# A change to a kernel

A Trainium2 kernel in raw Bass. Each change is traced through the code before it is run; then its result is given, and at the end why.

## The inputs

The reference program's inputs, by name, type and shape:

~~~text
x: float32 [4, 512, 128]
ctx_512: float32 [4, 77, 64]
g_xattn: float32 [4]
g_ffn: float32 [4]
L0_xattn_Wq: float32 [128, 128]
L0_xattn_bq: float32 [128]
L0_xattn_Wk: float32 [64, 128]
L0_xattn_bk: float32 [128]
L0_xattn_Wv: float32 [64, 128]
L0_xattn_bv: float32 [128]
L0_xattn_Wo: float32 [128, 128]
L0_xattn_bo: float32 [128]
L0_ffn_w1: float32 [512, 128]
L0_ffn_b1: float32 [512]
L0_ffn_w2: float32 [128, 512]
L0_ffn_b2: float32 [128]
L0_ffn_gamma: float32 [128]
L0_ffn_beta: float32 [128]
L1_xattn_ln1_g: float32 [128]
L1_xattn_ln1_b: float32 [128]
L1_xattn_ln2_g: float32 [128]
L1_xattn_ln2_b: float32 [128]
L1_xattn_a1_wq: float32 [16, 128, 32]
L1_xattn_a1_wk: float32 [16, 128, 32]
L1_xattn_a1_wv: float32 [16, 128, 32]
L1_xattn_a1_li1_w: float32 [512, 128]
L1_xattn_a1_li1_b: float32 [128]
L1_xattn_a1_lnx_g: float32 [128]
L1_xattn_a1_lnx_b: float32 [128]
L1_xattn_a1_lny_g: float32 [128]
L1_xattn_a1_lny_b: float32 [128]
L1_xattn_a1_ln3_g: float32 [128]
L1_xattn_a1_ln3_b: float32 [128]
L1_xattn_a1_li2_w: float32 [128, 512]
L1_xattn_a1_li2_b: float32 [512]
L1_xattn_a1_li3_w: float32 [512, 128]
L1_xattn_a1_li3_b: float32 [128]
L1_xattn_a2_wq: float32 [16, 128, 32]
L1_xattn_a2_wk: float32 [16, 64, 32]
L1_xattn_a2_wv: float32 [16, 64, 32]
L1_xattn_a2_li1_w: float32 [512, 128]
L1_xattn_a2_li1_b: float32 [128]
L1_xattn_a2_lnx_g: float32 [128]
L1_xattn_a2_lnx_b: float32 [128]
L1_xattn_a2_lny_g: float32 [64]
L1_xattn_a2_lny_b: float32 [64]
L1_xattn_a2_ln3_g: float32 [128]
L1_xattn_a2_ln3_b: float32 [128]
L1_xattn_a2_li2_w: float32 [128, 512]
L1_xattn_a2_li2_b: float32 [512]
L1_xattn_a2_li3_w: float32 [512, 128]
L1_xattn_a2_li3_b: float32 [128]
L1_ffn_Wq: float32 [16, 8, 128]
L1_ffn_bq: float32 [16, 8]
L1_ffn_Wk: float32 [16, 8, 128]
L1_ffn_bk: float32 [16, 8]
L1_ffn_Wv: float32 [16, 8, 128]
L1_ffn_bv: float32 [16, 8]
L1_ffn_We: float32 [8, 128, 128]
L1_ffn_be: float32 [8, 128]
L1_ffn_Wsw: float32 [8, 128]
L1_ffn_bsw: float32 [8]
L1_ffn_gamma: float32 [128]
L1_ffn_beta: float32 [128]
L2_xattn_Wq: float32 [128, 128]
L2_xattn_bq: float32 [128]
L2_xattn_Wk: float32 [64, 128]
L2_xattn_bk: float32 [128]
L2_xattn_Wv: float32 [64, 128]
L2_xattn_bv: float32 [128]
L2_ffn_rW1: float32 [128, 256]
L2_ffn_rb1: float32 [256]
L2_ffn_rW2: float32 [256, 4]
L2_ffn_rb2: float32 [4]
L2_ffn_We1: float32 [4, 128, 512]
L2_ffn_be1: float32 [4, 512]
L2_ffn_We2: float32 [4, 512, 128]
L2_ffn_be2: float32 [4, 128]
L3_xattn_Wq: float32 [128, 128]
L3_xattn_Wkv: float32 [256, 64]
L3_xattn_Wo: float32 [128, 128]
L3_ffn_Wqkv: float32 [384, 128]
L3_ffn_bqkv: float32 [384]
L3_ffn_Wo: float32 [128, 128]
L3_ffn_bo: float32 [128]
L3_ffn_g1: float32 [128]
L3_ffn_be1: float32 [128]
L3_ffn_g2: float32 [128]
L3_ffn_be2: float32 [128]
L3_ffn_Wg: float32 [8, 128]
L3_ffn_W1: float32 [8, 128, 512]
L3_ffn_b1: float32 [8, 512]
L3_ffn_W2: float32 [8, 512, 128]
L3_ffn_b2: float32 [8, 128]
~~~

## The kernel

This version passes the check below. Parts that the changes do not touch are left out, as marked.

~~~python
from contextlib import ExitStack
import concourse.bass as bass
import numpy as np
from concourse import mybir
F32 = mybir.dt.float32
BF16 = mybir.dt.bfloat16
ALU = mybir.AluOpType
ACT = mybir.ActivationFunctionType
AX = mybir.AxisListType
B, S, D = 4, 512, 128
C, KC = 64, 77
HEADS = 16
HID = 512
NT = S // 128
SLOTS = 2
# ... lines 16 to 61 left out
GROUPS = {
# ... lines 63 to 84 left out
    def did(self, *name):
        self.n += 1
        if name:
            self.table[name] = self.n
        return self.sem, 1
# ... lines 90 to 94 left out
def program(nc, xT, ctxT, const, packs, l2w, w1, w2, out, tables):
    ctx = ExitStack()
    with ctx:
        def sb(name, shape, dt=F32):
            return ctx.enter_context(nc.sbuf_tensor(name, shape, dt))
        def sem(name):
            return ctx.enter_context(nc.semaphore(name))
        ps = ctx.enter_context(nc.psum_tensor("ps", [128, 8, 512], F32))
        PSB = [ps[:, b, :] for b in range(8)]
        def lin(u):
            return PSB[u]
        def scb(i):
            return PSB[2 + i]
# ... lines 108 to 110 left out
        cst = sb("cst", [128, ncst])
        K, at = {}, 0
# ... lines 113 to 115 left out
        W = {}
        wt = {}
        for g, items in GROUPS.items():
            wt[g] = sb("w_" + g, [128, sum(c for _, _, c in items)])
            at = 0
            W[g] = {}
            for name, rows, cols in items:
                W[g][name] = wt[g][0:rows, at:at + cols]
                at += cols
        identb = sb("identb", [128, 128], BF16)
        w1q = sb("w1q", [128, 512], BF16)
        w2q = sb("w2q", [128, 4, 128], BF16)
        gate = sb("gate", [128, 8])
        wabs = sb("wabs", [128, 4])
        xall = sb("xall", [128, B * S])
        call = sb("call", [64, B * KC])
        cnorm = sb("cnorm", [64, B * KC])
        xs = sb("xs", [128, SLOTS, S])
        xn = sb("xn", [128, SLOTS, S])
        sq = sb("sq", [128, SLOTS, S])
        rs = sb("rs", [128, SLOTS, S])
        x1 = sb("x1", [128, SLOTS, S])
        x2 = sb("x2", [128, SLOTS, S])
        cs = sb("cs", [64, SLOTS, KC])
        cn = sb("cn", [64, SLOTS, KC])
        qT = sb("qT", [128, SLOTS, 4, S])
        kt = sb("kt", [128, SLOTS, 4, KC])
        spare = sb("spare", [128, 768])
        part = sb("part", [128, SLOTS, S])
        vx = sb("vx", [KC, SLOTS, 512])
        big = sb("big", [128, HEADS, S])
        pt = sb("pt", [128, 4, 1024])
        pp = sb("pp", [128, 2, 4, S])
        vt = sb("vt", [128, NT, 512])
        small = sb("small", [128, SLOTS, 336])
        base = sb("base", [128, E1])
# ... lines 152 to 157 stand in the diff
        l2e = pt[:].rearrange("p a b -> p (a b)")[:, 0:2 * E2 * 512]
        hid = [big[:, 4 * u:4 * u + 4, :] for u in range(SLOTS)]
        flat = pt[:].rearrange("p a b -> p (a b)")
        groups = range((TILES + 3) // 4)
        by_expert = nc.dram_tensor("by_expert", (TILES * 128, ROW), F32, kind="Internal").ap()
# ... lines 163 to 165 left out
        loaded = {g: sem("loaded_" + g) for g in ["const", "x", "ctx", "w2", *GROUPS]}
# ... lines 167 to 180 left out
        TENSOR = Steps(sem("tensor_steps"), tables[0])
        SCALAR = Steps(sem("scalar_steps"), tables[1])
        VECTOR = Steps(sem("vector_steps"), tables[2])
# ... lines 184 to 186 left out
        U = range(SLOTS)
# ... lines 188 to 207 left out
        def rbank(x):
            return PSB[2 + x % 4] if x < 20 else scb(x % 3)
# ... lines 210 to 251 left out
        def cplace(dh, kind, u, a=0):
# ... lines 253 to 370 left out
        def _(sp):
            sp.dma_start(cst[:], const).then_inc(loaded["const"], 16)
            sp.dma_start(call[:], ctxT).then_inc(loaded["ctx"], 16)
            sp.dma_start(wt["l0"][:], packs["l0"]).then_inc(loaded["l0"], 16)
            sp.dma_start(xall[:], xT).then_inc(loaded["x"], 16)
            for g in ("l3", "l1", "l1f", "l2"):
                sp.dma_start(wt[g][:], packs[g]).then_inc(loaded[g], 16)
# ... lines 378 to 383 left out
            sp.dma_start(pp[:].rearrange("p a b s -> p (a b) s"), w2).then_inc(loaded["w2"], 16)
# ... lines 385 to 414 left out
        def _(pool):
# ... lines 416 to 452 left out
            with pool.Fori(0, TURNS) as t:
                pool.wait_ge(loaded["l0"], 16)
                pool.tensor_tensor(value_bias[:], K["ident"], W["l0"]["bv"].to_broadcast([128, 128]), ALU.mult)\
                    .then_inc(*POOL.did("l0x", "bias"))
                ones_beside("l0x", None)
# ... lines 458 to 460 left out
                ones_beside("l3x", "l2x y")
# ... lines 462 to 464 left out
            for i in range(B):
# ... lines 466 to 469 left out
                for j in (2, 3):
                    ins = pool.tensor_tensor(prods(i, j), qT[:, 0, i, :], keyed(j), ALU.mult)
# ... lines 472 to 487 left out
        def _(pe):
# ... lines 489 to 492 left out
            def norm(tag, src, ready, behind, late=0):
                for u in U:
                    pe.wait_ge(*ready(u))
                    pe.matmul(lin(u), K["centre"], src(u), start=True, stop=True).then_inc(*TENSOR.did(tag, "c", u))
# ... lines 497 to 502 stand in the diff
                if late:
                    pe.wait_ge(*VECTOR[tag, "n", 0])
                    unread(scb(0), late)
            def cross(tag, dh):
                def free(x):
                    h = cbefore(dh, x)
# ... lines 509 to 513 left out
                        pe.wait_ge(*SCALAR[tag, "exp", h[1], h[2]])
                def rowscores(u, a):
                    i, hf = a // 2, a % 2
                    x = cplace(dh, "R", u, a)
                    free(x)
# ... lines 519 to 524 stand in the diff
                        if dh == 8:
                            mm = pe.matmul(PSB[cbank(x) + b][:, 0:4 * KC], qT[at, u, 0, 128 * i:128 * i + 128],
                                           kt[at, u].rearrange("p k t -> p (k t)"), start=True, stop=True,
                                           tile_position=(32 * c, 0))
                        else:
                            mm = pe.matmul(PSB[cbank(x) + b][:, 0:4 * KC], qT[:, u, c, 128 * i:128 * i + 128],
                                           apart(u)[:, c], start=True, stop=True)
                    mm.then_inc(*TENSOR.did(tag, "R", u, a))
                def turned(u):
                    x = cplace(dh, "turned", u)
# ... lines 535 to 540 left out
                def colscore(u, a, b, less):
                    k, c = a // 2, 2 * (a % 2) + b
                    x = cplace(dh, "T", u, a)
# ... lines 544 to 549 left out
                    query = shift[at, u, :] if less else qT[at, u, 0 if dh == 8 else k, :]
# ... lines 551 to 563 left out
                def sums(u, k):
                    if dh == 8:
# ... lines 566 to 573 left out
                def values(u, k):
                    if dh == 8:
# ... lines 576 to 580 left out
                    for c in range(4):
                        at = 128 * k + 32 * c
                        mm = pe.matmul(PSB[k // 2 if dh == 8 else 0][32 * c:32 * c + 32, :], vx[:, u, at:at + 32],
                                       cprob(u, k)[:, c, :], start=dh == 32 or k % 2 == 0, stop=dh == 32 or k % 2 == 1,
# ... lines 585 to 864 left out
            def linear(tag, w, src, ready, rows=None):
                for u in U:
                    for r in ready(u):
                        pe.wait_ge(*r)
                    pe.matmul(lin(u), w, src(u), start=True, stop=True).then_inc(*TENSOR.did(tag, u))
# ... lines 870 to 878 left out
            def reduce4(tag, w, src, ready):
                for u in U:
                    for r in ready(u):
                        pe.wait_ge(*r)
                    for c in range(4):
                        mm = pe.matmul(lin(u), w[:, 128 * c:128 * c + 128], src(u)[:, c, :], start=c == 0, stop=c == 3)
                    mm.then_inc(*TENSOR.did(tag, u))
            def context_kv(tag, wk, wv, src, dh):
                for u in U:
                    for g in range(4 if dh == 32 else 1):
                        pe.matmul(scb(2 * u)[:, KC * g:KC * g + KC], wk[:, 128 * g:128 * g + 128], src[:, u, :],
                                  start=True, stop=True)
                    nv = 512 if dh == 32 else 128
                    mm = pe.matmul(scb(2 * u + 1)[0:KC, 0:nv], src[:, u, :], wv[:, 0:nv], start=True, stop=tag != "l0x")
                    if tag == "l0x":
                        if u == 0:
                            pe.wait_ge(*POOL["l0x", "bias"])
                        mm = pe.matmul(scb(2 * u + 1)[0:KC, 0:nv], K["ones"][:, 0:KC], value_bias[:], start=False, stop=True)
# ... lines 897 to 907 left out
            def experts(tag, E, W1, W2, src):
                def up(n):
                    e, u = n // 2, n % 2
                    for c in range(4):
                        if n:
                            pe.wait_ge(*SCALAR[tag + " act", (n - 1) // 2, (n - 1) % 2, c])
                        mm = pe.matmul(scb(c), W1(e)[:, 128 * c:128 * c + 128], src(u), start=True, stop=True)
# ... lines 915 to 919 left out
                def down(n):
# ... lines 921 to 924 left out
                    for c in range(4):
                        mm = pe.matmul(lin(u), W2(e)[:, 128 * c:128 * c + 128], hid[u][:, c, :], start=c == 0,
# ... lines 927 to 935 left out
            pe.wait_ge(loaded["const"], 16)
            for a in (0, 1):
                pe.wait_ge(*VECTOR["wabs", a])
                pe.matmul(lin(0)[:, a:a + 1], K["ones"], wabs[:, a:a + 1], start=True, stop=True)\
                    .then_inc(*TENSOR.did("wsum", a))
            pe.wait_ge(loaded["ctx"], 16)
            NC = B * KC
            pe.matmul(lin(1)[0:64, 0:NC], K["centre64"][0:64, :], call[:], start=True, stop=True)\
                .then_inc(*TENSOR.did("ctx c"))
# ... lines 945 to 960 stand in the diff
                        mm = pe.transpose(aux(u)[:, 128 * i:128 * i + 128], xs[:, u, 128 * i:128 * i + 128], ident)
                    mm.then_inc(*TENSOR.did("l0f xt", u))
                unread(scb(3), 6)
                pe.wait_ge(*VECTOR["l0f a", "offset"])
                unread(scb(3), 6)
                pe.wait_ge(*VECTOR["l0f inverse", 50, 0])
                unread(scb(3), 6)
                for u in U:
                    if u:
                        unread(scb(3), 6)
# ... lines 971 to 975 left out
                for u in U:
                    pe.wait_ge(*(VECTOR if u else SCALAR)["l0f xq", u])
                    for i in range(4):
                        if u:
                            pe.wait_ge(*VECTOR["l0f h", 0, i])
                        pe.matmul(scb(i), xq(u)[:, 128 * i:128 * i + 128], w1q[:], start=True, stop=True)\
                            .then_inc(*TENSOR.did("l0f h", u, i))
                def turned2(u, i):
                    sbb = scb(i).bitcast(BF16)
# ... lines 985 to 988 left out
                def second(u, i):
                    for c in range(4):
                        mm = pe.matmul(lin(u)[:, 128 * i:128 * i + 128], xq2(u)[:, c, 128 * i:128 * i + 128],
# ... lines 992 to 1014 left out
                norm("l1o", lambda u: xs[:, u, :], lambda u: VECTOR["l0f res", u], 5)
                norm("l1b", lambda u: x1[:, u, :], lambda u: VECTOR["l1 x1", u], 5, 3)
                w = W["l1"]
                pe.wait_ge(loaded["l1"], 16)
                def project(group):
                    for n in group:
# ... lines 1021 to 1023 left out
                        elif n == 2:
                            pe.wait_ge(*SCALAR["l1b", "rs", 1])
# ... lines 1026 to 1055 left out
                pe.wait_ge(loaded["l1f"], 16)
                for u in U:
                    pe.wait_ge(*VECTOR["l1f", "n", u])
                    pe.matmul(PSB[6 * u], w["Wq"], x1[:, u, :], start=True, stop=True).then_inc(*TENSOR.did("l1f q", u))
# ... lines 1060 to 1098 left out
                def expert(n):
                    u, e = n // E1, n % E1
                    pe.wait_ge(*VECTOR["l1f only", n])
                    mm = pe.matmul(lin(u), w["We"][:, 128 * e:128 * e + 128], only(n), start=e == 0, stop=False)
                    if e == E1 - 1:
                        pe.wait_ge(*SCALAR["l1f hotT wide", u])
                        mm = pe.matmul(lin(u), w["be"][0:E1, :], cwT(u, E1), start=False, stop=True)
# ... lines 1106 to 1130 left out
                    if n in (9, 14):
                        gates(n // 14, False)
                norm("l1g", lambda u: x2[:, u, :], lambda u: VECTOR["l1f x2", u], 0)
                w = W["l2"]
                pe.wait_ge(loaded["l2"], 16)
# ... lines 1136 to 1142 stand in the diff
                    for i in range(4):
                        mm = pe.matmul(scb(u)[:, KC * i:KC * i + KC], qT[:, u, 0, 128 * i:128 * i + 128],
                                       kt[:, u, 0, :], start=True, stop=True)
                    mm.then_inc(*TENSOR.did("l2x S", u))
                unread(lin(0), 6)
                for u in U:
                    pe.wait_ge(*VECTOR["l2x nrm", u])
                    for i in range(4):
                        mm = pe.transpose(aux(u)[0:KC, 128 * i:128 * i + 128], pX(u)[:, 0, i, :], ident)
                    mm.then_inc(*TENSOR.did("l2x T", u))
                for u in U:
                    pe.wait_ge(*SCALAR["l2x ev", u])
                    pe.matmul(lin(u), vx[:, u, 0:128], sq[0:KC, u, :], start=True, stop=True)\
                        .then_inc(*TENSOR.did("l2x y", u))
                pe.transpose(scb(3)[0:E2, 0:128], w["be2"], ident).then_inc(*TENSOR.did("l2f b2"))
                norm("l2f", lambda u: xs[:, u, :], lambda u: VECTOR["l2x res", u], 4)
                for u in U:
# ... lines 1160 to 1162 left out
                    for c in range(2):
                        mm = pe.matmul(scb(2 * u + c), w["rW1"][:, 128 * c:128 * c + 128], xn[:, u, :], start=True,
# ... lines 1165 to 1177 left out
                def up(n):
                    e, u = n // 2, n % 2
                    for c in range(4):
                        if n:
                            pe.wait_ge(*SCALAR["l2f act", n - 1, c])
                        pe.matmul(scb(c), l2e[:, 512 * e + 128 * c:512 * e + 128 * c + 128], xn[:, u, :], start=True,
# ... lines 1184 to 1186 left out
                def down(n):
# ... lines 1188 to 1192 left out
                    for i in range(4):
                        for c in range(4):
                            mm = pe.matmul(lin(u)[:, 128 * i:128 * i + 128], hid[u][:, c, 128 * i:128 * i + 128],
# ... lines 1196 to 1209 left out
                    for i in range(4):
                        mm = pe.matmul(aux(u)[:, 128 * i:128 * i + 128], x2[:, u, 128 * i:128 * i + 128], ident, start=False,
                                       stop=True, skip_group_check=True)
                    mm.then_inc(*TENSOR.did("l2f sum", u))
                w = W["l3"]
# ... lines 1215 to 1221 stand in the diff
                end_turn(pe, TENSOR, t + 2)
            w = W["l3"]
            for b in range(B):
                pe.matmul(PSB[b], K["centre"], x_of(b), start=True, stop=True).then_inc(*TENSOR.did("l3f c", b))
            for b in range(B):
                pe.wait_ge(*SCALAR["l3f sq", b])
                pe.matmul(PSB[4 + b], K["mean"], squares(b), start=True, stop=True).then_inc(*TENSOR.did("l3f v", b))
            for n, (kind, b) in enumerate(QKV):
                if n < 4:
                    pe.wait_ge(*SCALAR["l3f rs", n])
# ... lines 1232 to 1274 left out
            def centred2(i):
# ... lines 1276 to 1278 left out
                pe.matmul(PSB[3], K["centre"], zs(i), start=True, stop=True).then_inc(*TENSOR.did("l3g c", i))
# ... lines 1280 to 1314 left out
            pe.wait_ge(loaded["w2"], 16)
# ... lines 1316 to 1364 left out
            def centred(n):
                pe.wait_ge(*VECTOR["z", n])
                pe.matmul(PSB[n], K["centre"], zs(n), start=True, stop=True).then_inc(*TENSOR.did("l3h c", n))
# ... lines 1368 to 1378 left out
        def _(act):
# ... lines 1380 to 1385 left out
            def norm(tag, twice=False):
                for u in U:
                    act.wait_ge(*TENSOR[tag, "c", u])
                    A(sq[:, u, :], lin(u), ACT.Square).then_inc(*SCALAR.did(tag, "sq", u))
                for u in U:
                    act.wait_ge(*TENSOR[tag, "v", u])
                    A(rs[:, u, :], aux(u), ACT.Ln, bias=K["eps twice"] if twice else eps,
                      scale=1.0 + EPS if twice else 1.0).then_inc(*SCALAR.did())
                    act.wait_ge(*SCALAR.last())
                    A(rs[:, u, :], rs[:, u, :], ACT.Exp, scale=-0.5).then_inc(*SCALAR.did(tag, "rs", u))
            def cross(tag, dh):
# ... lines 1397 to 1421 left out
                def share(u):
                    act.wait_ge(*TENSOR[tag, "shares", u])
                    A(rs[:, u, :], PSB[cbank(34 + u)], ACT.Ln).then_inc(*SCALAR.did(tag, "log", u))
                def inverse(u):
                    act.wait_ge(*SCALAR[tag, "log", u])
                    A(rs[:, u, :], rs[:, u, :], ACT.Exp, scale=-1.0).then_inc(*SCALAR.did(tag, "inv", u))
# ... lines 1428 to 1455 left out
            def attend():
# ... lines 1457 to 1462 left out
                for m in range(34):
# ... lines 1464 to 1471 left out
                    if m >= 5 and m % 4 == 1:
                        Q = (m - 5) // 4
                        act.wait_ge(*TENSOR["a1", "AV", 4 * Q + 3])
                        A(qT[:, Q // 4, Q % 4, :], PSB[0], ACT.Identity).then_inc(*SCALAR.did("a1", "o", Q))
                    if m >= 4 and m % 4 == 0:
# ... lines 1477 to 1480 left out
                        A(sq[:, Q % 2, :], PSB[1], ACT.Identity).then_inc(*SCALAR.did("a1", "den", Q))
            def attend_past():
                for u in U:
                    act.wait_ge(*TENSOR["l1f", "suffix", u])
                    A(sq[:, u, :], PSB[5 - 5 * u], ACT.Identity).then_inc(*SCALAR.did("l1f", "suffix", u))
                for m in range(34):
# ... lines 1487 to 1494 left out
                    if m >= 9 and m % 8 == 1:
                        r = (m - 9) // 8
                        act.wait_ge(*TENSOR["l1f", "AV", 8 * r + 7])
                        A(kept_sums(r), PSB[0], ACT.Identity).then_inc(*SCALAR.did("l1f", "kept", r))
# ... lines 1499 to 1510 left out
            def mlp(tag, b2):
                gelu_set()
                for u in U:
                    for c in range(4):
                        act.wait_ge(*TENSOR[tag + " h", u, c])
                        A(hid[u][:, c, :], scb(c), ACT.Gelu, bias=b2[:, c:c + 1])\
                            .then_inc(*SCALAR.did(tag + " gelu", u, c))
                exp_set()
            def experts(tag, E, b1, func):
                for n in range(2 * E):
# ... lines 1521 to 1523 left out
                    for c in range(4):
                        act.wait_ge(*TENSOR[tag + " up", e, u, c])
                        A(hid[u][:, c, :], scb(c), func, bias=b1[:, 4 * e + c:4 * e + c + 1])\
# ... lines 1527 to 1530 left out
                    A(sq[:, u, :], aux(u), ACT.Identity).then_inc(*SCALAR.did(tag + " rep", e, u))
# ... lines 1532 to 1539 left out
            act.wait_ge(loaded["const"], 16)
            NC = B * KC
            act.wait_ge(*TENSOR["ctx c"])
            A(sq[0:64, 0, 0:NC], lin(1)[0:64, 0:NC], ACT.Square).then_inc(*SCALAR.did("ctx sq"))
            act.wait_ge(*TENSOR["ctx v"])
# ... lines 1545 to 1550 stand in the diff
            with act.Fori(0, TURNS) as t:
# ... lines 1552 to 1557 stand in the diff
                    ins = A(xn[:, 1, 128 * i:128 * i + 128], aux(1)[:, 128 * i:128 * i + 128], ACT.Identity,
                            bias=sm(1, 40 + i, 1), scale=sm(1, 44 + i, 1))
                ins.then_inc(*SCALAR.did("l0f a", "n", 1))
                act.wait_ge(*VECTOR["l0f rounded", 50, 0])
                A(tq(0), xn[:, 0, :], ACT.Identity, bias=K["unmagic"]).then_inc(*SCALAR.did("l0f q1", 0))
                gelu_set()
                act.wait_ge(*TENSOR["l0f q1T", 0])
                A(xq(0), aux(0).bitcast(BF16)[:, 0:512], ACT.Identity).then_inc(*SCALAR.did("l0f xq", 0))
# ... lines 1566 to 1570 left out
                for i in range(4):
                    ins = A(hid[0][:, i, :], hid[0][:, i, :], ACT.Identity, bias=K["magic"], scale=sm(0, 64 + i, 1))
                ins.then_inc(*SCALAR.did("l0f rounded", 0))
                act.wait_ge(*SCALAR["l0f rounded", 0])
                A(tq2(0), hid[0].rearrange("p c s -> p (c s)"), ACT.Identity, bias=K["unmagic"]).then_inc(*SCALAR.did("l0f q2", 0))
                for i in range(4):
                    act.wait_ge(*TENSOR["l0f q2T", 0, i])
                    A(xq2(0)[:, :, 128 * i:128 * i + 128], scb(i).bitcast(BF16)[:, 0:512].rearrange("p (c s) -> p c s", c=4),
                      ACT.Identity).then_inc(*SCALAR.did("l0f xq2", 0, i))
                norm("l1o", True)
                norm("l1b")
                for n, (kind, u, c) in enumerate(MADE):
                    act.wait_ge(*TENSOR["a1 made", n])
                    to = qT[:, u, c, :] if kind == "q" else keyT(u, c) if kind == "k" else vals(u, c)
                    A(to, made_bank(n), ACT.Identity, scale=32 ** -0.5 if kind == "q" else 1.0)\
                        .then_inc(*SCALAR.did("a1 made", n))
                attend()
                act.wait_ge(loaded["l1"], 16)
                norm("a1n3")
                mlp("a1m", W["l1"]["a1_li2_b"])
                norm("l1c")
                norm("l1d")
                cross("a2", 32)
                norm("a2n3")
                mlp("a2m", W["l1"]["a2_li2_b"])
                norm("l1f")
                for u in U:
                    act.wait_ge(*TENSOR["l1f k", u])
                    act.wait_ge(*VECTOR["l1f biases"])
                    for k in range(4):
                        ins = A(keyT(u, k), PSB[2 + 5 * u], ACT.Identity, bias=bkm[:, k:k + 1], scale=K["part"][:, k:k + 1])
                    ins.then_inc(*SCALAR.did("l1f k", u))
                act.wait_ge(*TENSOR["l1f q", 1])
                for k in range(4):
                    ins = A(qT[:, 1, k, :], PSB[6], ACT.Identity, bias=bqm[:, k:k + 1], scale=part_scaled[:, k:k + 1])
                ins.then_inc(*SCALAR.did("l1f q", 1))
                attend_past()
                for u in U:
                    act.wait_ge(*TENSOR["l1f hotT", u])
                    turned = PSB[(1, 2)[u]].bitcast(BF16)[0:E1, 0:512]
                    A(hotT(u), turned, ACT.Identity).then_inc(*SCALAR.did("l1f hotT", u))
                    A(cwT(u, E1), turned, ACT.Identity).then_inc(*SCALAR.did("l1f hotT wide", u))
# ... lines 1613 to 1616 left out
                for u in U:
                    act.wait_ge(*TENSOR["l1f kept", u])
                    A(sq[:, u, :], aux(u), ACT.Identity).then_inc(*SCALAR.did("l1f kept", u))
                norm("l1g")
                norm("l2x")
                for u in U:
                    act.wait_ge(*VECTOR["l2x sub", u])
                    A(pX(u)[:, 0], pX(u)[:, 0], ACT.Exp).then_inc(*SCALAR.did("l2x exp", u))
                for u in U:
                    act.wait_ge(*TENSOR["l2x T", u])
                    A(sq[0:KC, u, :], aux(u)[0:KC, :], ACT.Identity).then_inc(*SCALAR.did("l2x ev", u))
                act.wait_ge(loaded["l2"], 16)
# ... lines 1629 to 1659 left out
            for b in range(B):
# ... lines 1661 to 1663 left out
                A(rstds(b), rstds(b), ACT.Exp, scale=-0.5).then_inc(*SCALAR.did("l3f rs", b))
            for b in range(B):
                act.wait_ge(*TENSOR["l3f qkv", "v", b])
                A(valued(b), qkv_bank(8 + b), ACT.Identity, bias=W["l3"]["bqkv"][:, 2:3]).then_inc(*SCALAR.did("l3f value", b))
            def scores_out(i):
# ... lines 1669 to 1671 left out
                A(scores, PSB[0], ACT.Identity).then_inc(*SCALAR.did("l3f scores", i))
# ... lines 1673 to 1675 left out
            def shares_out(i):
# ... lines 1677 to 1679 left out
                A(shares_t, PSB[1], ACT.Identity).then_inc(*SCALAR.did("l3f shares", i))
            def norm2(i):
# ... lines 1682 to 1686 left out
                A(rstds(i), rstds(i), ACT.Exp, scale=-0.5).then_inc(*SCALAR.did("l3g rs", i))
# ... lines 1688 to 1699 left out
            for n in range(B):
                act.wait_ge(*TENSOR["moe tokens", n])
                whole = 4 if n < 3 else 3
                A(flat[:, 2048 + ROW * 4 * n:2048 + ROW * (4 * n + whole)].rearrange("p (t r) -> p t r", r=ROW)[:, :, 0:128],
                  PSB[n][:, 0:128 * whole].rearrange("p (t r) -> p t r", r=128), ACT.Identity)\
                    .then_inc(*SCALAR.did("moe tokens", n))
            A(tokens(15)[:, 0:128], PSB[3][:, 384:512], ACT.Identity).then_inc(*SCALAR.did("moe token tile"))
# ... lines 1707 to 1715 left out
            for n in range(B):
# ... lines 1717 to 1721 left out
                A(rstds(n), rstds(n), ACT.Exp, scale=-0.5).then_inc(*SCALAR.did("l3h rs", n))
        @block.vector
        def _(v):
            def chain(ins):
                ins.then_inc(*VECTOR.did())
                v.wait_ge(*VECTOR.last())
            def norm(tag, dst, then=lambda u: None):
                for u in U:
# ... lines 1730 to 1735 stand in the diff
            def residual(tag, u, y, g, bias=None):
                if bias is not None:
                    chain(v.tensor_scalar(xn[:, u, :], y, bias, None, ALU.add))
                    y = xn[:, u, :]
                v.scalar_tensor_tensor(xs[:, u, :], y, gate[:, g:g + 1], xs[:, u, :], ALU.mult, ALU.add)\
                    .then_inc(*VECTOR.did(tag, u))
            def context_kv(tag, bk, dh):
                for u in U:
                    v.wait_ge(*TENSOR[tag, "kv", u])
                    keys, vals = scb(2 * u), scb(2 * u + 1)
                    if dh == 32:
# ... lines 1747 to 1751 left out
                    elif tag == "l2x":
# ... lines 1753 to 1765 left out
            def cross(tag, dh):
                def maxima(u, a):
                    i, hf = a // 2, a % 2
                    b = cbank(cplace(dh, "R", u, a))
                    v.wait_ge(*TENSOR[tag, "R", u, a])
                    top = tops(u)[:, i, 2 * hf:2 * hf + 2, :] if dh == 8 else \
# ... lines 1772 to 1781 left out
                def over(u, k):
                    v.wait_ge(*TENSOR[tag, "AV", u, k])
                    v.wait_ge(*SCALAR[tag, "inv", u, k])
                    v.tensor_tensor(qT[:, u, k, :], PSB[0], inverses(u, k), ALU.mult).then_inc(*VECTOR.did(tag, "O", u, k))
# ... lines 1786 to 1794 left out
                def divided(u):
                    v.wait_ge(*SCALAR[tag, "inv", u])
                    v.wait_ge(*VECTOR[tag, "joined", u, 1])
                    v.tensor_tensor(xn[:, u, :], part[:, u, :], rs[:, u, :], ALU.mult).then_inc(*VECTOR.did(tag, "o", u))
# ... lines 1799 to 1815 left out
            def attend(residual_of):
# ... lines 1817 to 1832 left out
                def inverse(Q, lo, hi):
                    v.wait_ge(*SCALAR["a1", "den", Q])
                    ins = v.reciprocal(rs[:, Q % 2, lo:hi], sq[:, Q % 2, lo:hi])
                    if hi == S:
# ... lines 1837 to 1840 left out
                        v.tensor_tensor(own, own, rs[:, Q % 2, :], ALU.mult).then_inc(*VECTOR.did("a1", "O", Q // 4, Q % 4))
# ... lines 1842 to 1950 left out
            def experts(tag, E, b2, acc):
                for n in range(2 * E):
# ... lines 1953 to 1959 left out
                    else:
                        t = part[:, u, :]
                        chain(v.scalar_tensor_tensor(t, lin(u), b2[:, e:e + 1], sq[:, u, :], ALU.add, ALU.mult))
                        v.tensor_tensor(a, a, t, ALU.add).then_inc(*VECTOR.did(tag + " out", e, u))
            def token_norm(tag, src):
                for u in U:
                    for i in range(4):
                        ins = v.bn_stats(sm(u, 6 * i, 6), src(u)[:, 128 * i:128 * i + 128])
# ... lines 1968 to 1972 left out
                for i in range(4):
                    last = v.tensor_scalar(xn[:, 0, 128 * i:128 * i + 128], src(0)[:, 128 * i:128 * i + 128],
# ... lines 1975 to 1979 left out
            def quantise(name, u, src, dst, mw, at):
                am, inv = sm(u, at, 4), sm(u, at + 4, 4)
                chain(v.tensor_reduce(am, src, AX.X, ALU.max, apply_absolute_value=True))
# ... lines 1983 to 1990 left out
                for i in range(4):
                    last = v.tensor_scalar(src[:, i, :], src[:, i, :], inv[:, i:i + 1], MAGIC, ALU.mult, ALU.add)
                last.then_inc(*VECTOR.did("l0f rounded", at, u))
                if u:
                    v.wait_ge(*VECTOR["l0f rounded", at, u])
                    v.tensor_scalar(dst, src, MAGIC, None, ALU.subtract).then_inc(*VECTOR.did(name, u))
            v.wait_ge(loaded["const"], 16)
            v.tensor_copy(identb[:], K["ident"])
            v.wait_ge(loaded["l0"], 16)
            for a, w in enumerate((W["l0"]["w1T"], W["l0"]["w2T"])):
# ... lines 2001 to 2003 left out
            chain(v.tensor_scalar(wabs[:, 0:2], lin(0)[:, 0:2], 1.0 / (D * HID), EPS, ALU.mult, ALU.max))
            chain(v.reciprocal(wabs[:, 2:4], wabs[:, 0:2]))
            for a, (w, wq) in enumerate(((W["l0"]["w1T"], w1q[:]), (W["l0"]["w2T"], w2q[:].rearrange("p c f -> p (c f)")))):
# ... lines 2007 to 2010 left out
            v.wait_ge(*SCALAR["ctx rs"])
            chain(v.tensor_tensor(cnorm[:], lin(1)[0:64, 0:NC], rs[0:64, 0, 0:NC], ALU.mult))
# ... lines 2013 to 2015 left out
            v.tensor_copy(beforeb[:], K["before"])
# ... lines 2017 to 2019 left out
            for g in ("x", "ctx"):
                v.wait_ge(loaded[g], 16)
            with v.Fori(0, TURNS) as t:
                for u in U:
                    v.tensor_copy(cs[:, u, :], call[:, bass.ds((t * SLOTS + u) * KC, KC)])
# ... lines 2025 to 2034 stand in the diff
                for u in U:
                    v.wait_ge(*TENSOR["l0x y", u])
                    residual("l0x res", u, lin(u), 0, W["l0"]["bo"])
                for u in U:
                    v.wait_ge(*TENSOR["l0f xt", u])
                token_norm("l0f a", lambda u: aux(u))
                for u in U:
                    v.wait_ge(*(SCALAR if u else VECTOR)["l0f a", "n", u])
                    x3 = xn[:, u, :].rearrange("p (i f) -> p i f", i=4)
                    g3 = W["l0"]["gammar"].unsqueeze(1).to_broadcast([128, 4, 128])
                    b3 = W["l0"]["betar"].unsqueeze(1).to_broadcast([128, 4, 128])
# ... lines 2046 to 2050 left out
                for u in U:
                    for i in range(4):
                        v.wait_ge(*TENSOR["l0f h", u, i])
                        v.scalar_tensor_tensor(hid[u][:, i, :], scb(i), sm(u, 50 + i, 1), W["l0"]["b1r"], ALU.mult,
# ... lines 2055 to 2058 left out
                for i in range(4):
                    v.wait_ge(*TENSOR["l0f q2T", 1, i])
                    v.tensor_copy(xq2(1)[:, :, 128 * i:128 * i + 128],
                                  scb(i).bitcast(BF16)[:, 0:512].rearrange("p (c s) -> p c s", c=4))\
                        .then_inc(*VECTOR.did("l0f xq2", 1, i))
                for u in U:
                    for i in range(4):
                        if i == 0:
                            v.wait_ge(*TENSOR["l0f y", u, 3])
                        last = v.scalar_tensor_tensor(xn[:, u, 128 * i:128 * i + 128], lin(u)[:, 128 * i:128 * i + 128],
                                                      sm(u, 60 + i, 1), W["l0"]["b2r"], ALU.mult, ALU.add)
# ... lines 2070 to 2075 left out
                w = W["l1"]
                v.wait_ge(loaded["l1"], 16)
                for u in U:
                    v.tensor_scalar(cn[:, u, :], cnorm[:, bass.ds((t * SLOTS + u) * KC, KC)], W["l1"]["a2_lny_g"],
                                    W["l1"]["a2_lny_b"], ALU.mult, ALU.add).then_inc(*VECTOR.did())
                norm("l1o", lambda u: x1[:, u, :], lambda u: affine("l1 x1", u, x1, x1, w["ln1_g"], w["ln1_b"]))
# ... lines 2082 to 2084 left out
                norm("l1b", lambda u: xn[:, u, :], twofold)
                def joined(u):
                    v.wait_ge(*TENSOR["a1 li1", u])
                    v.scalar_tensor_tensor(x2[:, u, :], PSB[2 + u], W["l1"]["a1_li1_b"], x1[:, u, :], ALU.add, ALU.add)\
                        .then_inc(*VECTOR.did("a1 x2", u))
                attend(joined)
                norm("a1n3", lambda u: xn[:, u, :], lambda u: affine("a1m in", u, xn, xn, w["a1_ln3_g"], w["a1_ln3_b"]))
                for u in U:
                    v.wait_ge(*TENSOR["a1m y", u])
                    chain(v.scalar_tensor_tensor(x2[:, u, :], lin(u), w["a1_li3_b"], x2[:, u, :], ALU.add, ALU.add))
                    v.tensor_tensor(x1[:, u, :], x1[:, u, :], x2[:, u, :], ALU.add).then_inc(*VECTOR.did("a1 x1", u))
                context_kv("a2", None, 32)
                norm("l1c", lambda u: x1[:, u, :], lambda u: affine("l1c x1", u, x1, x1, w["ln2_g"], w["ln2_b"]))
# ... lines 2098 to 2117 left out
                v.wait_ge(loaded["l1f"], 16)
# ... lines 2119 to 2122 left out
                v.tensor_scalar(bqm[:], part_scaled[:], w["bq"], None, ALU.mult).then_inc(*VECTOR.did("l1f biases"))
# ... lines 2124 to 2126 left out
                    ins = v.tensor_scalar(qT[:, 0, k, :], PSB[0], w["bq"], part_scaled[:, k:k + 1], ALU.add, ALU.mult)
# ... lines 2128 to 2174 left out
                def mixed(u):
# ... lines 2176 to 2178 left out
                    chain(v.tensor_tensor(x2[:, u, :], lin(u), sq[:, u, :], ALU.mult))
# ... lines 2180 to 2193 left out
                def added(u):
                    affine("l1g aff", u, xn, xn, w["gamma"], w["beta"])
                    v.wait_ge(*VECTOR["l1g aff", u])
                    residual("l1f res", u, xn[:, u, :], 5)
                norm("l1g", lambda u: xn[:, u, :], added)
# ... lines 2199 to 2208 stand in the diff
                        .then_inc(*VECTOR.did("l2x sub", u))
                for u in U:
                    v.wait_ge(*SCALAR["l2x exp", u])
                    s = sm(u, 4, 4)
                    chain(v.tensor_reduce(s, pX(u)[:, 0], AX.X, ALU.add))
                    chain(v.reciprocal(s, s))
                    v.tensor_tensor(pX(u)[:, 0], pX(u)[:, 0], bc(s, KC), ALU.mult).then_inc(*VECTOR.did("l2x nrm", u))
                for u in U:
                    v.wait_ge(*TENSOR["l2x y", u])
                    residual("l2x res", u, lin(u), 2, w["bv"])
                v.wait_ge(*TENSOR["l2f b2"])
                v.tensor_copy(part[0:E2, 0, 0:128], scb(3)[0:E2, 0:128]).then_inc(*VECTOR.did("l2f b2"))
                norm("l2f", lambda u: xn[:, u, :])
# ... lines 2222 to 2240 left out
                def weighed(n):
# ... lines 2242 to 2245 left out
                    for i in range(4):
                        o, a, by = lin(u)[:, 128 * i:128 * i + 128], x2[:, u, 128 * i:128 * i + 128], view(u, 64, E2)[:, i, e:e + 1]
# ... lines 2248 to 2251 left out
                    weighed(n)
                    if n == 2:
                        cw_turned("l2f", E2)
                for u in U:
# ... lines 2256 to 2265 stand in the diff
                    v.wait_ge(*TENSOR["l3x y", u])
                    residual("l3x res", u, lin(u), 3)
                    v.wait_ge(*VECTOR.last())
                    v.tensor_copy(xall[:, bass.ds((t * SLOTS + u) * S, S)], xs[:, u, :])
                end_turn(v, VECTOR, t + 2)
            w = W["l3"]
# ... lines 2272 to 2281 left out
            for b in range(B):
                v.wait_ge(*SCALAR["l3f rs", b])
                v.tensor_tensor(zs(b), PSB[b], rstds(b), ALU.mult).then_inc(*VECTOR.did("l3f n", b))
            def biased(n):
# ... lines 2286 to 2288 left out
                v.tensor_scalar(qT[:, at, b, :], qkv_bank(n), w["bqkv"][:, at:at + 1], None, ALU.add)\
                    .then_inc(*VECTOR.did("l3f qkv", kind, b))
            def products(i):
# ... lines 2292 to 2294 left out
                for j in (0, 1):
                    ins = v.tensor_tensor(prods(i, j), qT[:, 0, i, :], keyed(j), ALU.mult)
# ... lines 2297 to 2324 left out
            def normed2(i):
                v.wait_ge(*SCALAR["l3g rs", i])
# ... lines 2327 to 2413 left out
            def result(n):
                v.wait_ge(*SCALAR["l3h rs", n])
# ... lines 2416 to 2497 left out
~~~

## The check

Each version is built for the chip and then run in the instruction-level simulator with its race detector on. The run must end, and the outputs must be finite and agree with the reference within bounds. A version can fail by a data race, a semaphore race, a deadlock, NaN or inf, wrong values, a read of memory that it has not written, or a refusal by the build. The simulator fills memory that was never written with NaN and refuses most reads of bytes that still belong to an earlier tile.

## Change 1, to the kernel above

~~~diff
--- before.py
+++ after.py
@@ -152,6 +152,7 @@
         peak = sb("peak", [128, 2, 4, 4])
         minus = sb("minus", [128, 4], BF16)
         value_bias = sb("value_bias", [128, 128])
+        centred_q = {tag: sb("centred_q_" + tag, [128, 128]) for tag in ("l0x", "l2x", "l3x")}
         bkm, bqm, part_scaled = (sb(name, [128, 4]) for name in ("bkm", "bqm", "part_scaled"))
         crest = sb("crest", [128, SLOTS, 4, 4, 4])
         beyond, beforeb, onesb = (sb(name, [128, 128], BF16) for name in ("beyond", "beforeb", "onesb"))
@@ -497,6 +498,11 @@
                 for u in U:
                     pe.wait_ge(*SCALAR[tag, "sq", u])
                     pe.matmul(aux(u), K["mean"], sq[:, u, :], start=True, stop=True).then_inc(*TENSOR.did(tag, "v", u))
+                if tag in centred_q:
+                    if tag == "l2x":
+                        pe.wait_ge(*SCALAR["centred q", "l3x"])
+                    for u in U:
+                        pe.matmul(lin(u), centred_q[tag][:], src(u), start=True, stop=True).then_inc(*TENSOR.did(tag + " q", u))
                 if tag in ("l0x", "l2x", "l3x", "l1c"):
                     pe.wait_ge(*VECTOR["a2" if tag == "l1c" else tag, "kv", 0])
                 unread(scb(0), behind)
@@ -519,6 +525,8 @@
                     if a == 0:
                         pe.wait_ge(*VECTOR[tag, "kv", u])
                         pe.wait_ge(*VECTOR[tag, "q", u])
+                    if u == 0 and a == 2 and dh == 8:
+                        pe.wait_ge(*SCALAR[tag, "rs", 1])
                     for b in (0, 1):
                         c = 2 * hf + b
                         at = slice(32 * c, 32 * c + 32)
@@ -945,16 +953,20 @@
             pe.wait_ge(*SCALAR["ctx sq"])
             pe.matmul(aux(1)[0:64, 0:NC], K["mean64"][0:64, :], sq[0:64, 0, 0:NC], start=True, stop=True)\
                 .then_inc(*TENSOR.did("ctx v"))
+            pe.wait_ge(loaded["l0"], 16)
+            pe.matmul(scb(1)[:, 0:128], K["centre"], W["l0"]["Wq"], start=True, stop=True).then_inc(*TENSOR.did("centred q", "l0x"))
             end_turn(pe, TENSOR, 1)
-            pe.wait_ge(loaded["l0"], 16)
             with pe.Fori(0, TURNS) as t:
                 unread(lin(0), 4)
                 pe.wait_ge(*VECTOR["begin", 1])
                 context_kv("l0x", W["l0"]["Wk"], W["l0"]["Wv"], cs, 8)
                 norm("l0x", lambda u: xs[:, u, :], lambda u: VECTOR["begin", u], 4)
-                linear("l0x q", W["l0"]["Wq"], lambda u: xn[:, u, :], lambda u: [VECTOR["l0x", "n", u]])
                 cross("l0x", 8)
                 linear("l0x y", W["l0"]["Wo"], lambda u: xn[:, u, :], lambda u: [VECTOR["l0x", "o", u]])
+                for n, g in enumerate(("l2", "l3")):
+                    pe.wait_ge(loaded[g], 16)
+                    pe.matmul(scb(1)[:, 128 * n:128 * n + 128], K["centre"], W[g]["Wq"], start=True, stop=True)\
+                        .then_inc(*TENSOR.did("centred q", g + "x"))
                 for u in U:
                     pe.wait_ge(*VECTOR["l0x res", u])
                     for i in range(4):
@@ -1136,7 +1148,6 @@
                 unread(scb(0), 6)
                 context_kv("l2x", w["Wk"], w["Wv"], cs, 8)
                 norm("l2x", lambda u: xs[:, u, :], lambda u: VECTOR["l1f res", u], 4)
-                linear("l2x q", w["Wq"], lambda u: xn[:, u, :], lambda u: [VECTOR["l2x", "n", u]])
                 for u in U:
                     pe.wait_ge(*VECTOR["l2x q", u])
                     pe.wait_ge(*VECTOR["l2x", "kv", 1])
@@ -1215,7 +1226,6 @@
                 pe.wait_ge(loaded["l3"], 16)
                 context_kv("l3x", w["Wk"], w["Wv"], cs, 8)
                 norm("l3x", lambda u: xs[:, u, :], lambda u: VECTOR["l2f res", u], 4)
-                linear("l3x q", w["Wq"], lambda u: xn[:, u, :], lambda u: [VECTOR["l3x", "n", u]])
                 cross("l3x", 8)
                 linear("l3x y", w["Wo"], lambda u: xn[:, u, :], lambda u: [VECTOR["l3x", "o", u]])
                 unread(scb(3), 6)
@@ -1545,6 +1555,8 @@
             A(rs[0:64, 0, 0:NC], aux(1)[0:64, 0:NC], ACT.Ln, bias=eps[0:64, :]).then_inc(*SCALAR.did())
             act.wait_ge(*SCALAR.last())
             A(rs[0:64, 0, 0:NC], rs[0:64, 0, 0:NC], ACT.Exp, scale=-0.5).then_inc(*SCALAR.did("ctx rs"))
+            act.wait_ge(*TENSOR["centred q", "l0x"])
+            A(centred_q["l0x"][:], scb(1)[:, 0:128], ACT.Identity).then_inc(*SCALAR.did("centred q", "l0x"))
             end_turn(act, SCALAR, 1)
             act.wait_ge(loaded["l3"], 16)
             A(gate[:], W["l3"]["gates"], ACT.Tanh).then_inc(gated, 1)
@@ -1552,6 +1564,9 @@
                 exp_set()
                 norm("l0x")
                 cross("l0x", 8)
+                act.wait_ge(*TENSOR["centred q", "l3x"])
+                for n, tag in enumerate(("l2x", "l3x")):
+                    A(centred_q[tag][:], scb(1)[:, 128 * n:128 * n + 128], ACT.Identity).then_inc(*SCALAR.did("centred q", tag))
                 token_rstd("l0f a")
                 act.wait_ge(*VECTOR["l0f a", "offset"])
                 for i in range(4):
@@ -1730,6 +1745,10 @@
                     v.wait_ge(*SCALAR[tag, "rs", u])
                     v.tensor_tensor(dst(u), lin(u), rs[:, u, :], ALU.mult).then_inc(*VECTOR.did(tag, "n", u))
                     then(u)
+            def scaled(tag, u):
+                v.wait_ge(*TENSOR[tag + " q", u])
+                v.wait_ge(*SCALAR[tag, "rs", u])
+                chain(v.tensor_tensor(xn[:, u, :], lin(u), rs[:, u, :], ALU.mult))
             def affine(name, u, dst, src, g, b):
                 v.wait_ge(*VECTOR.last())
                 v.tensor_scalar(dst[:, u, :], src[:, u, :], g, b, ALU.mult, ALU.add).then_inc(*VECTOR.did(name, u))
@@ -2025,10 +2044,9 @@
                     v.tensor_copy(xs[:, u, :], xall[:, bass.ds((t * SLOTS + u) * S, S)])\
                         .then_inc(*VECTOR.did("begin", u))
                 context_kv("l0x", W["l0"]["bk"], 8)
-                norm("l0x", lambda u: xn[:, u, :])
-                for u in U:
-                    v.wait_ge(*TENSOR["l0x q", u])
-                    v.tensor_scalar(qT[:, u, 0, :], lin(u), W["l0"]["bq"], 8 ** -0.5, ALU.add, ALU.mult)\
+                for u in U:
+                    scaled("l0x", u)
+                    v.tensor_scalar(qT[:, u, 0, :], xn[:, u, :], W["l0"]["bq"], 8 ** -0.5, ALU.add, ALU.mult)\
                         .then_inc(*VECTOR.did("l0x", "q", u))
                 cross("l0x", 8)
                 v.wait_ge(gated, 1)
@@ -2199,10 +2217,9 @@
                 w = W["l2"]
                 v.wait_ge(loaded["l2"], 16)
                 context_kv("l2x", w["bk"], 8)
-                norm("l2x", lambda u: xn[:, u, :])
-                for u in U:
-                    v.wait_ge(*TENSOR["l2x q", u])
-                    v.tensor_scalar(qT[:, u, 0, :], lin(u), w["bq"], None, ALU.add).then_inc(*VECTOR.did("l2x q", u))
+                for u in U:
+                    scaled("l2x", u)
+                    v.tensor_scalar(qT[:, u, 0, :], xn[:, u, :], w["bq"], None, ALU.add).then_inc(*VECTOR.did("l2x q", u))
                 for u in U:
                     v.wait_ge(*TENSOR["l2x S", u])
                     softmax_sub(scb(u)[:, 0:4 * KC].rearrange("p (j k) -> p j k", j=4), pX(u)[:, 0], sm(u, 0, 4), 2)\
@@ -2256,10 +2273,10 @@
                     v.wait_ge(*TENSOR["l2f sum", u])
                     residual("l2f res", u, aux(u), 6)
                 context_kv("l3x", 0.0, 8)
-                norm("l3x", lambda u: xn[:, u, :])
                 for u in U:
                     v.wait_ge(*TENSOR["l3x q", u])
-                    v.tensor_scalar(qT[:, u, 0, :], lin(u), 8 ** -0.5, None, ALU.mult)\
+                    v.wait_ge(*SCALAR["l3x", "rs", u])
+                    v.scalar_tensor_tensor(qT[:, u, 0, :], lin(u), 8 ** -0.5, rs[:, u, :], ALU.mult, ALU.mult)\
                         .then_inc(*VECTOR.did("l3x", "q", u))
                 cross("l3x", 8)
                 for u in U:
~~~

### Trace

1. Hunks in order.
- Three SBUF tiles `centred_q_*` [128,128] F32.
- PE `norm`: for l0x/l2x/l3x, two matmuls into `lin(u)` signalling `tag + " q"`; l2x also waits on `SCALAR["centred q","l3x"]`.
- PE `rowscores`: a wait on `SCALAR[tag,"rs",1]` at u=0, a=2, dh=8.
- PE prologue: centre×Wq into `scb(1)` = PSB[3]; the l0 wait moves before `end_turn`.
- PE loop: `linear("l0x q")` goes; l2 and l3 products into PSB[3] columns 0-127 and 128-255. The l2x and l3x `linear` calls go.
- ACT: one copy before the loop, two after `cross("l0x")`.
- Vector: `scaled` added; three `norm` calls replaced; l3x uses one `scalar_tensor_tensor`.

2. Algebra. matmul gives lhsT.T @ rhs. `matmul(scb(1)[:, 0:128], K["centre"], Wq)` gives centreᵀWq, and the later `matmul(lin(u), centred_q, src(u))` gives Wqᵀ·centre·x. The old path computed Wqᵀ((centre·x)∘rs). Is rs constant down a column, so that it can move outside? The filling `matmul(aux(u), K["mean"], sq)` feeds rs; with a mean matrix every row of a token column is the same, so the per-token scale commutes with a product over partitions. Biases: l0x still does (q+bq)·8^-0.5 after scaling, l2x q+bq, and l3x (lin·8^-0.5)·rs. The values agree up to fp32 rounding.

3. Overwriting `lin(u)`. The "c" result sits in PSB[0] and PSB[1], and the q matmul replaces it. Who still reads it? Formerly VectorE (`tensor_tensor(dst(u), lin(u), rs)`) and ACT Square. The vector read is removed for these tags. The PE loop waits on `SCALAR[tag,"sq",0]` and then `["sq",1]` before the q matmuls, so both squares are finished.

4. `centred_q["l0x"]`, first read at t=0. ACT writes it before `end_turn(act, SCALAR, 1)`. PE has no wait naming it, but it waits in-turn on `SCALAR["l0x","sq",1]`, an instruction issued after the copy on ACT. ScalarE is strict FIFO by the Trainium skill's PSUM page, and the turn boundary lies between. The body of `end_turn` is left out; the step counts are plainly restarted there, since loop bodies reuse them, which needs the earlier increments to be over. Later turns only read this tile.

5. The l2x and l3x tiles. ACT copies both after `wait_ge(*TENSOR["centred q","l3x"])`. At l2x PE waits on `SCALAR["centred q","l3x"]`, the later copy, which covers both; the l3x read comes afterwards on PE. The next turn's rewrite follows the turn boundary and the new `TENSOR["centred q","l3x"]`, itself behind every earlier PE read.

6. PSB[3] before the loop products. Can a reader from `cross("l0x", 8)` be outstanding? PE has just run `linear("l0x y")`, which waits on `VECTOR["l0x","o",1]`. `divided(1)` waits on inv 1 and joined 1; inv 1 follows log 1, which reads the shares bank. Probabilities must have left their banks before the value matmuls that feed joined. The exact schedule lies in omitted lines, but every visible dependency points backwards from "o" 1.

7. PSB[3] after them. The next visible writer is `pe.matmul(scb(i), xq(u)...)` with u=0, i=1. It follows `SCALAR["l0f xq",0]`, issued after both copies on ACT. The unread calls between use `scb(3)` = PSB[5], and `xt` goes to `aux`. Lines 971-975 are omitted. For the prologue product, the next writer is `context_kv` (`scb(1)` at u=0), beyond `end_turn` and `VECTOR["begin",1]`.

8. Two start=True matmuls in PSB[3]: the second clears has_written bits only, never data, as the Trainium skill's PSUM page says. Neither accumulates, so columns 0-127 survive. ACT reads after both, so no bank collision arises either.

9. The lost "n" wait. PE used to wait on `VECTOR[tag,"n",1]`, which implied rs 1 and thus that ACT had read `aux(1)`. Now R(0,0) starts after `VECTOR[tag,"q",0]`, which covers only rs 0. Could R(0,0) or R(0,1) write aux(1)? Each writes `cbank(x)+b`, two banks. The added wait at a==2 fits placements starting in the scb banks: pairs 2-3, 4-5, then 6-7. If u=1 went first, its a==0 wait on `q` 1 would imply rs 1 anyway. `cbank` and `cplace` are left out, so this stays the weakest joint. The kv banks are safe: vector runs `context_kv` for both u before q 0.

10. l2x lacks the a==2 wait. Its S matmuls use `scb(u)` after `VECTOR["l2x q",u]`; aux is written only after `VECTOR["l2x nrm",u]`, later than q 1, hence after rs 1. `unread(lin(0),6)` follows both q waits, so the vector read of lin(0) is over.

11. `scaled` in the vector stream. It waits on `TENSOR[tag + " q", u]`, signalled in `norm` under the same tuple, and on rs u; `chain` then completes the xn write before `tensor_scalar` reads xn. Operands are one PSUM and one SBUF tensor, legal for VectorE. The l3x form also takes one PSUM input, and rs has its own wait. Later ACT writes to rs[u] in `share(u)` follow shares u, hence R and q of that u.

12. xs is read later by PE now. Its next writer is `residual`, after `TENSOR["l0x y",u]`, behind the q matmul on PE; l2x and l3x are alike.

13. Deadlock. PE waits on loaded l2 and l3 in the first turn; SP issues both in its straight load list with no wait between printed lines. ACT's wait on the l3x product follows its whole l0x cross, which PE needs finished first, so no cycle forms. Moving the kv wait behind the q matmuls adds none, since kv matmuls were issued earlier.

14. Names. `VECTOR["l0x","n",u]`, and the same for l2x and l3x, no longer exist. The printed users were the removed `linear` lines; `late` applies only to l1b. Omitted lines could hold another user, not visible here.

15. Space grows by 3·512 = 1536 bytes per partition. Widths of `cst` and of the weight groups are omitted, so the total cannot be formed.

16. Weighing. No fault was found in the printed lines. The riskiest new access is the row-score write into an aux bank while ACT still reads aux(1) for the rs logarithm; `pe.wait_ge(*SCALAR[tag, "rs", 1])` at a==2 closes it if the first two places avoid banks 6 and 7. A data race there leads the residual risks, then space. The forecast is a pass.

Verdict before the run: it passes the check (chance of passing: 82 in 100).

### Result

The version passed the check.

## Why change 1 passed

A near version failed with a data race:

~~~text
PsumBankConflict: PSUM bank conflict (core 0): Activation READ(ps) and the earlier PE WRITE(ps) both use PSUM bank 3, partitions 0-31, and nothing orders them: the earlier instruction is PE instruction #183 and engine Activation is only synchronized with PE instructions through #182.
Prior Instruction I-1095 :  PE Matmult wait:S[loaded_l3]>=16 out=[dt.float32@ps_set+1664:[[4096, 128], [1, 128]]] in=[dt.float32@w_l3_set:[[1088, 128], [1, 128]], dt.float32@cst_set+128:[[2855, 128], [1, 128]]] start_tensor_calc=True stop_tensor_calc=True tile_size=(128, 128) tile_position=(0, 0)  update:S[tensor_steps]++1
[cut]
~~~

From that version to this one:

~~~diff
--- before.py
+++ after.py
@@ -1565,6 +1565,6 @@
                 norm("l0x")
                 cross("l0x", 8)
+                act.wait_ge(*TENSOR["centred q", "l3x"])
                 for n, tag in enumerate(("l2x", "l3x")):
-                    act.wait_ge(*TENSOR["centred q", tag])
                     A(centred_q[tag][:], scb(1)[:, 128 * n:128 * n + 128], ACT.Identity).then_inc(*SCALAR.did("centred q", tag))
                 token_rstd("l0f a")
~~~

The easiest place to break was PSUM bank 3. In the turn PE writes `scb(1)[:, 128 * n:128 * n + 128]` twice, n=0 for l2x and n=1 for l3x, and ACT copies both halves out. The columns are disjoint, but the checker judges by bank and quadrant.

`act.wait_ge(*TENSOR["centred q", "l3x"])` stands before the copy loop, so ACT reads nothing until the second matmul has finished.

The near version waited per tag inside the loop. Its l2x copy was synchronised with PE only through #182, while PE instruction #183, which waits on `loaded_l3` and writes 128 columns further on in bank 3, was not ordered with that copy. The message names exactly that pair. The rule, that two engines may not touch one bank and quadrant unordered even at disjoint columns, is in both the message and the Trainium skill's PSUM page, which measured such pairs colliding.

The other exposed place is the lost `VECTOR[tag, "n", u]` wait. For l2x, the q waits cover both rs values before aux is written again. For l0x and l3x, `pe.wait_ge(*SCALAR[tag, "rs", 1])` at a == 2 stands in; the bank placement is not printed, so its exact cover is only likely. The simulator pass settles nothing about the chip.

The trace in hindsight. The forecast was right. Step 8 holds the deciding fact: "ACT reads after both, so no bank collision arises either"; the near version shows what the single wait prevents. Step 16 nevertheless ranked the aux(1) access as riskiest, so the place the near version broke was closed in one clause.

Steps 6, 7, 9, 14 and 15 rested on left-out lines: the cross schedule, lines 971-975, `cbank` and `cplace`, other users of the "n" names, and tile widths. In step 4 the claim that step counts are restarted rests on the unseen `end_turn`. Step 2 takes `K["centre"]` as symmetric, since the old path gave its transpose times x, and takes `K["mean"]` as a mean matrix; their contents are not printed, and the value comparison that passed agrees with both.

The result settles, for the simulator, the space, name and aux(1) doubts.

To carry over. When several matmuls fill disjoint columns of one PSUM bank and quadrant and another engine copies them out piece by piece, check that the first copy waits for the last matmul into that bank, not only for its own piece, or that each later matmul waits for the copies before it.
